# A change to a kernel

A Trainium2 kernel in Tile for eight cores. Each change is traced through the code before it is run; then its result is given, and at the end why.

## The inputs

From the reference program:

~~~python
kernel_name = 'mk_cond_seq_d2_seqx_r4_d69f15'
~~~

The reference program's inputs, by name, type and shape, before any split over the cores:

~~~text
x: bfloat16 [16, 256, 256]
cond_1024: bfloat16 [16, 256]
condB_cfgscale: bfloat16 [16]
L0_cond_norm_in_w: bfloat16 [256]
L0_cond_pre_w: bfloat16 [256, 256]
L0_cond_harm_w: bfloat16 [256, 16]
L0_cond_harm_b: bfloat16 [256]
L0_cond_style_w: bfloat16 [256, 256]
L0_cond_merge_w: bfloat16 [256, 512]
L0_cond_merge_b: bfloat16 [256]
L0_cond_ffn_w1: bfloat16 [1024, 256]
L0_cond_ffn_b1: bfloat16 [1024]
L0_cond_ffn_w2: bfloat16 [256, 1024]
L0_cond_ffn_b2: bfloat16 [256]
L0_cond_norm_out_w: bfloat16 [256]
L1_cond_W_ada: bfloat16 [256, 256]
L1_cond_b_ada: bfloat16 [256]
L1_cond_ln1_g: bfloat16 [256]
L1_cond_ln1_b: bfloat16 [256]
L1_cond_Wqkv: bfloat16 [3072, 256]
L1_cond_qn_g: bfloat16 [64]
L1_cond_qn_b: bfloat16 [64]
L1_cond_kn_g: bfloat16 [64]
L1_cond_kn_b: bfloat16 [64]
L1_cond_Wout: bfloat16 [256, 1024]
L1_cond_mlp_g: bfloat16 [256]
L1_cond_mlp_b: bfloat16 [256]
L1_cond_Wgate: bfloat16 [8, 256]
L1_cond_fc1s: bfloat16 [8, 1024, 256]
L1_cond_b1s: bfloat16 [8, 1024]
L1_cond_fc2s: bfloat16 [8, 256, 1024]
L1_cond_b2s: bfloat16 [8, 256]
~~~

## The kernel

This version passes the check below. Parts that the changes do not touch are left out, as marked.

~~~python
import numpy as np
import ml_dtypes
import concourse.bass as bass
from concourse import mybir
from concourse.libnrt import ArmIdentity, get_fabric
F32 = mybir.dt.float32
F16 = mybir.dt.float16
BF = mybir.dt.bfloat16
AF = mybir.ActivationFunctionType
OP = mybir.AluOpType
AX = mybir.AxisListType
ENG = mybir.EngineType
GROUPS = [list(range(8))]
CORES = ("core_a", "core_b", "hbm")
NPASS = 6
CAP = 96
NPC = 4
LAG = 8
RATE = 1
ND = 1
PACE = (1, 1, 1, 2, 2, 3)
def input_shard_spec():
    return {
        "x": (CORES, None, None),
        "cond_1024": (CORES, None),
        "condB_cfgscale": (CORES,),
        "L1_cond_fc1s": (CORES, None, None),
        "L1_cond_fc2s": (CORES, None, None),
        "L0_cond_ffn_w1": (CORES, None),
        "L0_cond_ffn_w2": (None, CORES),
        "L1_cond_Wout": (None, CORES),
    }
def _bf(a):
    return np.ascontiguousarray(a).astype(ml_dtypes.bfloat16)
def _consts():
    p = np.arange(128)
    ident = np.eye(128, dtype=np.float32)
    cent = np.eye(128, dtype=np.float32) - (p[:, None] // 64 == p[None, :] // 64) / 64.0
    T = 256
# ... lines 40 to 68 left out
    maskr = ((p % 16)[:, None] == np.arange(16)[None, :]).astype(np.float16)
    return _bf(cb1), _bf(cb2), _bf(selT.reshape(16, -1)), np.ascontiguousarray(cf), np.ascontiguousarray(maskr)
def kernel(tc, ins, outs):
    nc = tc.nc
    out = outs[0]
    PE, ACT, DVE, POOL, SP = nc.tensor, nc.scalar, nc.vector, nc.gpsimd, nc.sync
# ... lines 75 to 80 left out
    with tc.sbuf_pool(name="keep", bufs=1) as kp:
        def K(shape, dt, name):
            return kp.tile(shape, dt, name=name)
        CB1 = K([128, cb1_np.shape[1]], BF, "CB1")
        CB2 = K([128, cb2_np.shape[1]], BF, "CB2")
        CF = K([128, cf_np.shape[1]], F32, "CF")
        MR = K([128, 16], F16, "MR")
        b2all = K([8, 256], BF, "b2all")
        EXPO = K([128, 3], F32, "EXPO")
        E6, E5, ONE = EXPO[:, 0:1], EXPO[:, 1:2], EXPO[:, 2:3]
        VB = K([128, 24], F32, "VB")
        B1S = K([128, 64], F32, "B1S")
        tok = K([128, 4, 264], F32, "tok")
        gme = K([128, 8, 4], F32, "gme")
        gmx = K([128, 8, 4], F32, "gmx")
        gm = gme[:].rearrange("p e n -> p n e")
        WALL = K([128, 8, 4096], BF, "WALL")
        tokn = K([128, 4, 256], BF, "tokn")
        IDB, ONES, HST = CB1[:, 0:128], CB1[:, 640:768], CB1[0:16, 768:1024]
        FOLD = CB1[:, 128:640].rearrange("p (k t) -> p k t", k=2)
        CENT, TRI = CB2[:, 0:128], CB2[:, 128:256]
        SEL = CB2[:, 256:416]
        IOTAB = CB2[:, 416 : 416 + CAP]
        IDF, THR0, CPS, STEP = CF[:, 0:128], CF[:, 128:129], CF[:, 129 : 129 + NPASS], CF[:, 129 + NPASS : 129 + 2 * NPASS]
        SLOT = CF[0:CAP, 129 + 2 * NPASS : 130 + 2 * NPASS]
        B1, B2, BADA, LG, LB, MG, MLB = VB[:, 0:8], VB[:, 8:10], VB[:, 10:12], VB[:, 12:14], VB[:, 14:16], VB[:, 16:18], VB[:, 18:20]
        QB = VB[:, 20:21]
        fpool = tc.sbuf_pool(name="fr", bufs=1)
        fp = fpool.__enter__()
        fwork = tc.sbuf_pool(name="fw", bufs=2)
        wk = [fwork.__enter__()]
        front = tc.psum_pool(name="ps", bufs=1)
        ps = front.__enter__()
        share = {
            "aTa": "a", "q0": "a", "aTb": "b", "q1": "b", "LA": "c", "k0": "c", "LB": "d", "k1": "d",
# ... lines 116 to 118 left out
        def T(shape, dt, name):
            return fp.tile(shape, dt, name=name, tag=share.get(name, name))
        def W(shape, dt, tag, bufs=None):
            return wk[0].tile(shape, dt, name=tag, tag=tag, bufs=bufs)
        def A(shape=(128, 512), dt=F32):
            return ps.tile(list(shape), dt, name="A", tag="A", bufs=6)
# ... lines 125 to 135 left out
        SELT = SELTt[:].rearrange("p (t m) -> p t m", t=16)
        xt = T([128, 4, 256], BF, "xt")
        def vec(eng, tile_, row, key, n):
            eng.dma_start(out=tile_[row : row + n, :], in_=ins[key][:].rearrange("(c p) -> c p", p=128))
        def row(eng, dst, key):
            eng.dma_start(out=dst, in_=ins[key][:].rearrange("(o d) -> o d", o=1))
        def load_w(eng, name, key, ot, inn, pat="(t p) i -> p t i"):
            t = T([128, ot, inn], BF, name)
            eng.dma_start(out=t[:], in_=ins[key].rearrange(pat, p=128))
            return t
        TABLE = "natural_log_exp_and_others"
        ACT.preload_act_table_set(TABLE)
# ... lines 148 to 150 left out
        for _ in range(6):
            PE.matmul(pe_up[:], lhsT=sE[:, 0:128], rhs=sE[:], start=True, stop=True)
        for t_ in wrow + [b2row, SELTt]:
            DVE.memset(t_[:], 0.0)
# ... lines 155 to 200 left out
        def evac(dst, src, eng=None, scale=None, bias=None):
# ... lines 202 to 204 left out
            if eng == "v":
# ... lines 206 to 209 left out
                elif scale is None:
                    DVE.tensor_scalar(dst, src, bias, None, OP.add)
                else:
                    DVE.tensor_scalar(dst, src, scale, bias, OP.mult, OP.add)
            else:
                if scale is None and bias is None:
                    ACT.copy(dst, src)
                else:
                    ACT.activation(dst, src, AF.Identity, bias=0.0 if bias is None else bias, scale=1.0 if scale is None else scale)
        def transpose_rows(dst, src, ot, kc, scale=None, rhs=None, t0=0, eng=None):
            step = 8 if rhs is None else 4
            for c in range(kc):
                for g in range(0, ot, step):
                    n = min(step, ot - g)
                    pt = A([128, n, 128], BF if rhs is None else F32)
                    for i in range(n):
                        blk = src[:, t0 + g + i, c * 128 : (c + 1) * 128]
                        if rhs is None:
                            PE.transpose(pt[:, i, :], blk, IDB)
                        else:
                            PE.matmul(pt[:, i, :], lhsT=blk, rhs=rhs, start=True, stop=True)
                    evac(dst[:, c, g * 128 : (g + n) * 128], pt[:].rearrange("p n o -> p (n o)"), eng, scale=None if scale is None else scale(c))
                    yield
        def transpose_cols(dst, src, kc):
            for g in range(0, kc, 4):
                n = min(4, kc - g)
                pt = A([128, n, 256], BF)
                for i in range(n):
                    for o in range(2):
                        PE.transpose(pt[:, i, o * 128 : (o + 1) * 128], src[:, o, (g + i) * 128 : (g + i + 1) * 128], IDB)
                evac(dst[:, g : g + n, 0:256], pt[:])
                yield
        def rsqrt(dst, src, eps_, op=OP.add, tmp=None):
            tmp = dst if tmp is None else tmp
            if op == OP.max:
                DVE.tensor_scalar(tmp, src, eps_, None, op)
                ACT.activation(tmp, tmp, AF.Ln)
            else:
                ACT.activation(tmp, src, AF.Ln, bias=(E6 if eps_ == 1e-6 else E5)[0 : tmp.shape[0], :])
            ACT.activation(dst, tmp, AF.Exp, scale=-0.5)
        DVE.memset(EXPO[:, 0:1], 1e-6)
        DVE.memset(EXPO[:, 1:2], 1e-5)
        DVE.memset(EXPO[:, 2:3], 1.0)
        XR = T([128, 2, 264], BF, "XR")
        WGT = XR[:, :, 256:264]
        DVE.memset(XR[:], 0.0)
        VA = T([128, 10], F32, "VA")
        COND, NIW, HB, NOW = VA[:, 0:4], VA[:, 4:6], VA[:, 6:8], VA[:, 8:10]
# ... lines 258 to 263 left out
        SH1 = T([128, 8, 520], BF, "SH1")
        SH2 = T([128, 8, 1032], BF, "SH2")
        condT = T([128, 2, 2], BF, "condT")
        tgb = T([128, 2, 2], BF, "tgb")
# ... lines 268 to 271 left out
        FS = T([128, 4096], BF, "FS")
        def prep_gate():
            ph = A([16, 256], BF)
            for o in range(2):
                PE.transpose(ph[:, o * 128 : (o + 1) * 128], harm[:, o, :], IDB)
            hwT = T([16, 256], BF, "hwT")
            DVE.tensor_copy(hwT[:], ph[:])
# ... lines 279 to 282 left out
            for c in range(2):
                PE.matmul(pg[:, c, :], lhsT=hwT[:, c * 128 : (c + 1) * 128], rhs=HST, start=True, stop=True)
            yield from transpose_rows(preT, pre_n, 2, 2, scale=lambda c: NIW[:, c : c + 1], eng="v")
            for c in range(2):
# ... lines 287 to 292 left out
        def prep_dir():
            yield from transpose_rows(styT, sty_n, 2, 2, eng="v")
            ptg = A([128, 2, 2], F32)
            for m in range(2):
                for c in range(2):
                    PE.matmul(ptg[:, m, :], lhsT=styT[:, c, m * 128 : (m + 1) * 128], rhs=condT[:, c, :], start=(c == 0), stop=(c == 1))
            DVE.tensor_copy(tgb[:], ptg[:])
            ACT.activation(tsqb[:], ptg[:], AF.Square)
            ACT.activation(sg[:], condT[:], AF.Exp, scale=-1.0)
            prep_xr()
            yield
        def prep_target():
            pts = A([128, 2], F32)
            for c in range(2):
                PE.matmul(pts[:], lhsT=ONES, rhs=tsqb[:, c, :], start=(c == 0), stop=(c == 1))
            rsqrt(rnt[:], pts[:], 1e-24, OP.max, rnt[:])
            DVE.tensor_scalar(cfgh[:], cfgb[:], 2.0, -2.0, OP.min, OP.max)
            DVE.tensor_scalar(cfgh[:], cfgh[:], 0.5, None, OP.mult)
            DVE.tensor_scalar(omc[:], cfgh[:], -1.0, 1.0, OP.mult, OP.add)
            DVE.scalar_tensor_tensor(rnt[:], rnt[:], -1.0, cfgh[:], OP.mult, OP.mult)
            yield
        def prep_row():
            for b in range(2):
                pr = A([1, 256], F32)
                for c in range(2):
                    PE.matmul(pr[:], lhsT=tgb[:, c, b : b + 1], rhs=mrgT[:, 2 + c, :], start=(c == 0), stop=(c == 1))
                ACT.copy(wrow[b][0:1, :], pr[:])
            yield
        def prep_xr():
            pw = A([128, 2, 8], BF)
            for c in range(2):
                PE.transpose(pw[:, c, :], wg_n[:, c * 128 : (c + 1) * 128], IDB[0:8, 0:8])
            for c in range(2):
                DVE.tensor_copy(XR[:, c, c * 128 : (c + 1) * 128], IDB)
            DVE.tensor_copy(XR[:, :, 256:264], pw[:])
        def prep_share():
            p1 = A([128, 4, 128], BF)
            for c in range(2):
                PE.transpose(p1[:, c, :], w1p[:, c * 128 : (c + 1) * 128], IDB)
            for o in range(2):
                PE.transpose(p1[:, 2 + o, :], w2p[:, o, :], IDB)
            for c in range(2):
                ACT.activation(OWN1[:, c * 128 : (c + 1) * 128], p1[:, c, :], AF.Copy, scale=NOW[:, c : c + 1])
            ACT.copy(OWN1[:, 256:512], p1[:, 2:4, :].rearrange("p n o -> p (n o)"))
            pg = A([128, 8], F32)
            for c in range(2):
# ... lines 339 to 341 left out
        def prep_share2():
            pq = A([128, 4, 128], F32)
            for i in range(2):
                for c in range(2):
                    PE.matmul(pq[:, 2 * i + c, :], lhsT=qkvp[:, i, c * 128 : (c + 1) * 128], rhs=CENT, start=True, stop=True)
            evac(OWN2[:, 0:512], pq[:].rearrange("p n o -> p (n o)"), "s")
            p2 = A([128, 4, 128], BF)
            for c in range(2):
                PE.transpose(p2[:, c, :], qkvp[:, 2, c * 128 : (c + 1) * 128], IDB)
            for o in range(2):
                PE.transpose(p2[:, 2 + o, :], wop[:, o, :], IDB)
            ACT.copy(OWN2[:, 512:1024], p2[:].rearrange("p n o -> p (n o)"))
            po = A([128, 8], F32)
            for c in range(2):
                PE.matmul(po[:], lhsT=wop[:, c, :], rhs=WGT[:, c, :], start=(c == 0), stop=(c == 1))
            DVE.tensor_copy(OWN2[:, 1024:1032], po[:])
            with tc.collective(replica_groups=GROUPS, shared_outs=[SH1[:], SH2[:]], sems=2) as cc:
                i0 = cc.remote_dma_broadcast_einops(SH1[:], OWN1[:], remote_sem=cc.sems[0], repeat="R p f -> S p R f")
                i1 = cc.remote_dma_broadcast_einops(SH2[:], OWN2[:], remote_sem=cc.sems[1], repeat="R p f -> S p R f")
                cc.wait_inc(cc.sems[0], i0, acquire=[SH1[:]])
                cc.wait_inc(cc.sems[1], i1, acquire=[SH2[:]])
            yield
        def prep_ffn():
            pvb = A([128, 22], BF)
            PE.transpose(pvb[:], vpb[:], IDB[0:22, 0:22])
            DVE.tensor_copy(VB[:, 0:22], pvb[:])
            b2c = T([128, 2], BF, "b2c")
            DVE.tensor_copy(b2c[:], B2)
            pb2 = A([1, 8], F32)
            for c in range(2):
                PE.matmul(pb2[:], lhsT=b2c[:, c : c + 1], rhs=WGT[:, c, :], start=(c == 0), stop=(c == 1))
            DVE.tensor_copy(b2row[0:1, 256:264], pb2[:])
            yield
        def prep_shift():
            DVE.tensor_scalar(sg[:], sg[:], 1.0, None, OP.add)
            DVE.reciprocal(sg[:], sg[:])
            sil = T([128, 2, 2], BF, "sil")
# ... lines 379 to 385 left out
            lbb = T([128, 2], F32, "lbb")
            DVE.tensor_tensor(lbb[:], LB, BADA, OP.add)
            for m in range(2):
                DVE.tensor_scalar(sh[:, m, :], psh[:, m, :], lbb[:, m : m + 1], None, OP.add)
            yield
        def prep_gains():
            v_ = SELTt[0:16, 0:1024].rearrange("p (a d) -> p a d", d=64)
            for i in range(2):
                DVE.tensor_tensor(v_, v_, gains[:, i : i + 1, :].broadcast_to([16, 16, 64]), OP.mult)
            DVE.tensor_scalar(VB[:, 22:23], QB, VB[:, 21:22], 0.125, OP.mult, OP.mult)
            yield
        def prep_out():
            pvc = A([128, 64], BF)
            PE.transpose(pvc[:], vpc[:], IDB[0:64, 0:64])
            DVE.tensor_copy(B1S[:], pvc[:])
            yield
        def prep_fs(q):
            pt = A([128, 8, 128], BF)
            for i in range(8):
                if q < 2:
                    PE.transpose(pt[:, i, :], f1_n[:, i, q * 128 : (q + 1) * 128], IDB)
                else:
                    PE.transpose(pt[:, i, :], f2_n[:, i % 2, ((q - 2) * 4 + i // 2) * 128 : ((q - 2) * 4 + i // 2 + 1) * 128], IDB)
            yield
            DVE.tensor_copy(FS[:, q * 1024 : (q + 1) * 1024], pt[:].rearrange("p n o -> p (n o)"))
            yield
        def prep_expert():
            with tc.collective(replica_groups=GROUPS, shared_outs=[WALL[:]], sems=1) as cc:
                i0 = cc.remote_dma_broadcast_einops(WALL[:], FS[:], remote_sem=cc.sems[0], repeat="R p f -> S p R f")
                cc.wait_inc(cc.sems[0], i0, acquire=[WALL[:]])
        def background():
            pv = A([128, 10], BF)
            PE.transpose(pv[:], vpa[:], IDB[0:10, 0:10])
            DVE.tensor_copy(VA[:], pv[:])
            DVE.tensor_copy(condT[:].rearrange("p c b -> p b c"), COND.rearrange("p (b c) -> p b c", b=2))
# ... lines 421 to 450 left out
        def fill(n):
            for _ in range(n):
                done.add(next(bg, "end"))
        def need(name):
            while name not in done:
                fill(1)
        QA, QBB, QC, QD = (T([128, 2, 2, 512], BF, n) for n in ("LA", "LB", "LC", "LD"))
# ... lines 458 to 461 left out
        HB_ = (slice(0, 256), slice(256, 512))
        def lead():
# ... lines 464 to 474 left out
            for c in range(2):
                for j in range(4):
                    PE.transpose(px[:, c, j * 128 : (j + 1) * 128], xt[:, j, c * 128 : (c + 1) * 128], IDB)
            evac(xT[:], px[:], "v")
            for b in range(2):
# ... lines 480 to 483 left out
                evac(fT[:, :, HB_[b]], pf[:], "v" if b else "s")
                if not b:
                    fill(1)
            need("gate")
# ... lines 488 to 504 left out
            sc = W([128, 512], F32, "sc", 1)
            oms = W([128, 512], BF, "oms", 1)
            for b in range(2):
                DVE.tensor_scalar(rg[:, HB_[b]], pqs[:, HB_[b]], 1e-24, None, OP.max)
# ... lines 509 to 515 left out
            for b in range(2):
                h = HB_[b]
                DVE.scalar_tensor_tensor(sc[:, h], pd[:, h], rnt[:, b : b + 1], rg[:, h], OP.mult, OP.mult)
                DVE.tensor_scalar(oms[:, h], sc[:, h], omc[:, b : b + 1], None, OP.add)
                DVE.tensor_tensor(u[:, :, h], gT[:, :, h], oms[:, h].rearrange("p (o t) -> p o t", o=1).broadcast_to([128, 2, 256]), OP.mult)
            need("target")
            for b in range(2):
                DVE.tensor_scalar(sE[0:1, HB_[b]], sc[0:1, HB_[b]], -1.0, cfgh[0:1, b : b + 1], OP.mult, OP.add)
            for m in range(2):
                for c in range(2):
# ... lines 526 to 532 left out
            for m in range(2):
                PE.matmul(pr[:], lhsT=ONES, rhs=ysq[:, m, :], start=(m == 0), stop=(m == 1))
            ry = W([128, 512], BF, "oms", 1)
            ryf = W([128, 512], F32, "rg", 1)
            for b in range(2):
# ... lines 538 to 556 left out
        ZR = T([128, 2, 8, 2, 2, 1], F32, "ZR")
        redo = {}
        late = []
        def chain(b):
            x1, st, mv = (T([128, 2, w], F32, f"{n}{b}") for n, w in (("x1", 264), ("st", 6), ("mv", 2)))
            r1 = T([128, 2], F32, f"r1{b}")
            hn = T([128, 2, 256], BF, f"hn{b}")
            for n in range(2):
                pn = A([128, 264], F32)
                tt = slice(b * 256 + n * 128, b * 256 + (n + 1) * 128)
                PE.matmul(pn[:], lhsT=ONES, rhs=b2row[:], start=True, stop=False)
                for c in range(2):
                    PE.matmul(pn[:], lhsT=xT[:, c, tt], rhs=XR[:, c, :], start=False, stop=False)
# ... lines 570 to 574 left out
                DVE.bn_aggr(mv[:, n, :], st[:, n, :])
                evac(x1[:, n, :], pn[:], "s")
            rsqrt(r1[:], mv[:, :, 1], 1e-5)
            for n in range(2):
                DVE.tensor_scalar(hn[:, n, :], x1[:, n, 0:256], mv[:, n, 0:1], r1[:, n : n + 1], OP.subtract, OP.mult)
            yield 1
            hT = T([128, 2, 256], BF, f"hT{b}")
            phn = A([128, 2, 256], BF)
            for c in range(2):
                for n in range(2):
                    PE.transpose(phn[:, c, n * 128 : (n + 1) * 128], hn[:, n, c * 128 : (c + 1) * 128], IDB)
            for c in range(2):
                evac(hT[:, c, :], phn[:, c, :], "v", scale=LG[:, c : c + 1], bias=sh[:, c, b : b + 1])
            yield 1
            qh = T([128, 8, 256], BF, f"q{b}")
            kh = T([128, 8, 256], BF, f"k{b}")
            def qk(tp):
                return (qh if tp < 4 else kh)[:, 2 * (tp % 4) : 2 * (tp % 4) + 2, :]
            pvar = [None, None]
            sqs = []
            rB = [T([128, 256], BF, f"rB{i}{b}") for i in range(2)]
            def variance(tp):
                j = tp // 4
                if tp % 4 == 0:
                    pvar[j] = ps.tile([128, 256], F32, name="V", tag="V", bufs=2)
                for i in range(2):
                    t = 2 * (tp % 4) + i
                    PE.matmul(pvar[j][:], lhsT=SEL[:, 30 - 2 * t : 158 - 2 * t], rhs=sqs[tp][:, i, :], start=(t == 0), stop=(t == 7))
                if tp % 4 == 3:
                    rBf = W([128, 256], F32, "rBf", 1)
                    rsqrt(rB[j][:], pvar[j][:], 1e-5, tmp=rBf[:])
            def scale_pair(tp):
                pb = A([128, 2, 256])
                for i in range(2):
                    PE.matmul(pb[:, i, :], lhsT=SELT[:, 2 * tp + i, :], rhs=rB[tp // 4][:], start=True, stop=True)
                v_ = qk(tp)
                DVE.tensor_tensor(v_, pb[:], v_, OP.mult)
                if tp < 4:
                    DVE.tensor_scalar(v_, v_, VB[:, 22:23], None, OP.add)
            for tp in range(8):
                wo_ = 0 if tp < 4 else 256
                pq = A([128, 2, 256])
                for i in range(2):
                    m = (tp % 4) * 2 + i
                    for c in range(2):
                        PE.matmul(pq[:, i, :], lhsT=SH2[:, m, wo_ + c * 128 : wo_ + (c + 1) * 128], rhs=hT[:, c, :], start=(c == 0), stop=(c == 1))
                evac(qk(tp), pq[:], "s")
                sq = W([128, 2, 256], BF, "sq", 4)
# ... lines 623 to 631 left out
            variance(6)
            vS = T([128, 2, 16, 66], BF, f"vS{b}")
            POOL.memset(vS[:, :, :, 64:66], 1.0)
            for n in range(2):
                for hf in range(2):
                    pvv = A([128, 8, 64], F32)
                    for c in range(2):
                        PE.matmul(pvv[:].rearrange("p (r h) d -> p r (h d)", r=4), lhsT=hT[:, c, n * 128 : (n + 1) * 128], rhs=SH2[:, 4 * hf : 4 * hf + 4, 512 + c * 128 : 640 + c * 128], start=(c == 0), stop=(c == 1))
                    evac(vS[:, n, hf * 8 : (hf + 1) * 8, 0:64], pvv[:])
                    if not n:
                        if not hf:
                            variance(7)
                        else:
                            scale_pair(1)
                    else:
                        if not hf:
                            scale_pair(4)
                        else:
                            scale_pair(5)
                    yield 1
            oS = T([128, 2, 1024], BF, f"oS{b}")
            Ps = {}
            oT = T([128, 8, 256], BF, f"oT{b}")
            pw_ = []
            def flip_oT(t0):
                pt = A([128, 2, 256], BF)
                for t in range(2):
                    for n in range(2):
                        PE.transpose(pt[:, t, n * 128 : (n + 1) * 128], oS[:, n, (t0 + t) * 128 : (t0 + t + 1) * 128], IDB)
                evac(oT[:, t0 : t0 + 2, :], pt[:], "v" if t0 % 4 else "s")
            def project(t0):
                for n in range(2):
                    if t0 == 0:
                        pw_.append(A([128, 264], F32) if b else ps.tile([128, 264], F32, name="V", tag="V", bufs=2))
                    for t in range(t0, t0 + 2):
                        PE.matmul(pw_[n][:], lhsT=oT[:, t, n * 128 : (n + 1) * 128], rhs=SH2[:, t, 768:1032], start=(t == 0), stop=(t == 7))
            def attend(t):
                s = [A([128, 2, 256]) for _ in range(2)]
                for mt in range(2):
                    for hh in range(2):
                        PE.matmul(
                            s[hh][:, mt, :],
                            lhsT=kh[hh * 64 : hh * 64 + 64, t, mt * 128 : (mt + 1) * 128],
                            rhs=qh[hh * 64 : hh * 64 + 64, t, :],
                            start=True, stop=True,
                        )
                P = W([128, 2, 2, 256], BF, "P", 5)
                for hh in range(2):
                    ACT.activation(P[:, hh], s[hh][:], AF.Exp)
                Ps[t] = P
            def weigh(t):
                P = Ps[t]
                po = A([128, 2, 2, 66], F32)
                for nt in range(2):
                    for hh in range(2):
                        for mt in range(2):
                            PE.matmul(
                                po[:, nt, hh, :],
                                lhsT=P[:, hh, mt, nt * 128 : (nt + 1) * 128],
                                rhs=vS[:, mt, 2 * t + hh, :],
                                start=(mt == 0), stop=(mt == 1),
                            )
                rz = ZR[:, b, t]
                DVE.reciprocal(rz, po[:, :, :, 64:65])
                for nt in range(2):
                    DVE.tensor_tensor(
                        oS[:, nt, t * 128 : (t + 1) * 128].rearrange("p (h d) -> p h d", h=2),
                        po[:, nt, :, 0:64], rz[:, nt].broadcast_to([128, 2, 64]), OP.mult)
            for t in range(8):
                attend(t)
                if t < 2:
                    scale_pair(t + 2)
                    scale_pair(t + 6)
                yield 1
                if t:
                    weigh(t - 1)
                    yield 1
            for t0 in (0, 2, 4):
                flip_oT(t0)
            weigh(7)
            if b:
                zin = W([128, 64], F32, "sc", 1)
                zc = T([128, 1], BF, "zc")
                zv = ZR[:].rearrange("p b t n h o -> p (b t n h o)")
                DVE.tensor_scalar(zin[:], zv, 1e-20, None, OP.is_ge)
                DVE.scalar_tensor_tensor(zin[:], zv, 1e20, zin[:], OP.is_le, OP.mult, accum_out=zc[:])
            yield 1
            def residual():
                for n in range(2):
                    DVE.tensor_tensor(tok[:, 2 * b + n, 256:264], pw_[n][:, 256:264], x1[:, n, 256:264], OP.add)
                if b:
                    late[:] = [(pw_[n], x1) for n in range(2)]
                    return
                for n in range(2):
                    DVE.tensor_tensor(tok[:, n, 0:256], pw_[n][:, 0:256], x1[:, n, 0:256], OP.add)
                token_stats(0)
                token_stats(1)
            project(0)
            project(2)
            flip_oT(6)
            if b:
                pzc = A([1, 1])
                PE.matmul(pzc[:], lhsT=zc[:], rhs=ONES[:, 0:1], start=True, stop=True)
                DVE.tensor_copy(zint[:], pzc[:])
            project(4)
            project(6)
            residual()
            def exact():
                for h in range(16):
                    t, r = h // 2, slice(h % 2 * 64, h % 2 * 64 + 64)
                    for n in range(2):
                        s = A([128, 256])
                        PE.matmul(s[:], lhsT=qh[r, t, n * 128 : (n + 1) * 128], rhs=kh[r, t, :], start=True, stop=True)
                        m = W([128, 1], F32, "xm")
                        DVE.tensor_reduce(m[:], s[:], AX.X, OP.max)
                        DVE.tensor_scalar(m[:], m[:], -1.0, None, OP.mult)
                        P = W([128, 256], BF, "jk")
                        ACT.activation(P[:], s[:], AF.Exp, bias=m[:])
                        pt = A([128, 2, 128], BF)
                        for i in range(2):
                            PE.transpose(pt[:, i, :], P[:, i * 128 : (i + 1) * 128], IDB)
                        PT = W([128, 2, 128], BF, "oms", 1)
                        ACT.copy(PT[:], pt[:])
                        po = A([128, 66])
                        for i in range(2):
                            PE.matmul(po[:], lhsT=PT[:, i, :], rhs=vS[:, i, h, :], start=(i == 0), stop=(i == 1))
                        rz = W([128, 1], F32, "xz")
                        DVE.reciprocal(rz[:], po[:, 64:65])
                        DVE.tensor_scalar(oS[:, n, h * 64 : h * 64 + 64], po[:, 0:64], rz[:], None, OP.mult)
                for t0 in (0, 2, 4, 6):
                    flip_oT(t0)
                pw_.clear()
                for t0 in (0, 2, 4, 6):
                    project(t0)
                residual()
            redo[b] = exact
            yield 1
        def gating():
            def rest(n):
                DVE.tensor_tensor(tok[:, 2 + n, 0:256], late[n][0][:, 0:256], late[n][1][:, n, 0:256], OP.add)
            L = tok[:, :, 256:264]
            token_scale(0)
            token_norm(0, POOL, 0, 1)
            mx = W([128, 4, 1], F32, "mx", 1)
            DVE.tensor_reduce(mx[:], L, AX.X, OP.max)
            ge = W([128, 4, 8], F32, "ge", 1)
            DVE.tensor_tensor(ge[:], L, mx[:].broadcast_to([128, 4, 8]), OP.subtract)
            ACT.activation(ge[:], ge[:], AF.Exp)
            gs = W([128, 4, 1], F32, "gs", 1)
            rest(0)
            DVE.tensor_reduce(gs[:], ge[:], AX.X, OP.add)
            DVE.reciprocal(gs[:], gs[:])
            DVE.tensor_tensor(gm, ge[:], gs[:].broadcast_to([128, 4, 8]), OP.mult)
            POOL.tensor_copy(gmx[:], gme[:])
            rest(1)
            token_stats(2)
            token_stats(3)
            token_norm(0, DVE, 1, 2)
        zint = K([1, 1], mybir.dt.int32, "zint")
        tst = K([128, 4, 6], F32, "tst")
        tmv = K([128, 4, 2], F32, "tmv")
        trs = K([128, 4], F32, "trs")
        def token_stats(n):
            DVE.bn_stats(tst[:, n, :], tok[:, n, 0:256])
            DVE.bn_aggr(tmv[:, n, :], tst[:, n, :])
        def token_scale(b):
            tb = slice(2 * b, 2 * b + 2)
            rsqrt(trs[:, tb], tmv[:, tb, 1], 1e-5)
        def token_norm(b, eng=DVE, lo=0, hi=2):
            for n in range(2 * b + lo, 2 * b + hi):
                eng.tensor_scalar(tokn[:, n, :], tok[:, n, 0:256], tmv[:, n, 0:1], trs[:, n : n + 1], OP.subtract, OP.mult)
        order = tc.manual_schedule(engines={ENG.PE, ENG.Activation, ENG.DVE})
        order.__enter__()
        lead()
        c0, c1 = chain(0), chain(1)
        ahead = behind = 0
        live0 = live1 = True
        next(c0)
        next(c1)
        next(c0)
        next(c1)
        while live0 or live1:
            if live0:
                u = next(c0, "end")
                live0 = u != "end"
                ahead += u == 1
                fill(RATE)
            if (ahead >= LAG or not live0) and live1:
                live1 = next(c1, "end") != "end"
                ahead -= 1
                behind += 1
                fill(RATE)
        need("expert")
        order.__exit__(None, None, None)
        good = nc.values_load(zint[:], min_val=0, max_val=8192)
        with tc.If(good > 8191, preferred_fallthrough_block=True) as cmp:
            with tc.manual_schedule(engines={ENG.PE, ENG.Activation, ENG.DVE}):
                gating()
        with cmp.Else():
            for b in range(2):
                redo[b]()
            gating()
        order = tc.manual_schedule(engines={ENG.PE, ENG.Activation, ENG.DVE})
        order.__enter__()
        token_scale(1)
        front.__exit__(None, None, None)
        fwork.__exit__(None, None, None)
        fpool.__exit__(None, None, None)
        with (
            tc.sbuf_pool(name="bk", bufs=1, reuse_waits="tile") as bp,
            tc.sbuf_pool(name="bw", bufs=2, reuse_waits="tile") as bw,
            tc.psum_pool(name="pt", bufs=1, reuse_waits="tile") as pq2,
        ):
            wk[0] = bw
            def Q(shape, dt=F32):
                return pq2.tile(list(shape), dt, name="Q", tag="Q", bufs=3)
            def T(shape, dt, name):
                return bp.tile(shape, dt, name=name)
            VT = T([128, 8, 4], F32, "VT")
            VR = T([128, 4, 8, 16], F32, "VR")
            THR = T([128, 8], F32, "THR")
            every = T([128, 8, 4, 256], BF, "every")
            wal = [WALL[:, e] for e in range(8)]
            with tc.collective(replica_groups=GROUPS, shared_outs=[VT[:], THR[:], every[:]], sems=2 + NPC) as cc:
                i0 = cc.remote_dma_broadcast_einops(VT[:], gmx[:], remote_sem=cc.sems[0], rearrange="R P S F -> S P R F")
                def bank(i, shape=(128, 2, 256)):
                    return pq2.tile(list(shape), F32, name=f"acc{i}", tag=f"acc{i}", bufs=1)
                y0 = bank(0)
                V16 = bank(1, (128, 512))
                tokT = T([128, 2, 512], BF, "tokT")
                yd = [[(y0, 0), (y0, 1)]]
                def H():
                    return pq2.tile([128, 512], F32, name="H", tag="H", bufs=3)
                def token_flip(b):
                    pt = Q([128, 2, 256], BF)
                    for c in range(2):
                        for n in range(2):
                            PE.transpose(pt[:, c, n * 128 : (n + 1) * 128], tokn[:, 2 * b + n, c * 128 : (c + 1) * 128], IDB)
                    for c in range(2):
                        evac(tokT[:, c, HB_[b]], pt[:, c, :], "s", scale=MG[:, c : c + 1], bias=MLB[:, c : c + 1])
                def hidden(e, g, b, m0, nm):
                    ph_ = H()
                    for i in range(nm):
                        for c in range(2):
                            PE.matmul(ph_[:, i * 256 : (i + 1) * 256], lhsT=wal[e][:, c * 1024 + (m0 + i) * 128 : c * 1024 + (m0 + i + 1) * 128], rhs=tokT[:, c, HB_[b]], start=(c == 0), stop=(c == 1))
                    for i in range(nm):
                        ACT.activation(g[:, m0 + i, HB_[b]], ph_[:, i * 256 : (i + 1) * 256], AF.Gelu_apprx_tanh, bias=B1S[:, e * 8 + m0 + i : e * 8 + m0 + i + 1])
                def outer(e, g, n, k):
                    t_, i_ = yd[e][n]
                    PE.matmul(t_[:, i_, :], lhsT=g[:, k, n * 128 : (n + 1) * 128], rhs=wal[e][:, 2048 + k * 256 : 2048 + (k + 1) * 256], start=(k == 0), stop=(k == 7))
                def dense():
                    g = T([128, 8, 512], BF, "gd")
                    for m in range(0, 8, 2):
                        hidden(0, g, 0, m, 2)
                        yield
                    for m in range(0, 8, 2):
                        hidden(0, g, 1, m, 2)
                        yield
                        for k in range(4):
                            outer(0, g, m // 4, (m % 4) * 2 + k)
                        yield
                    y1 = pq2.tile([128, 2, 256], F32, name="H", tag="H", bufs=3)
                    yd[0] += [(y1, 0), (y1, 1)]
                    for n in (2, 3):
                        for k in range(8):
                            outer(0, g, n, k)
                            if k % 4 == 3:
                                yield
                dn = dense()
                def pace(n):
                    for _ in range(n):
                        next(dn, None)
# ... lines 904 to 916 left out
                for k in range(NPASS):
# ... lines 918 to 921 left out
                    pc = Q([128, 16])
                    PE.matmul(pc[:], lhsT=cnt[:].broadcast_to([128, 128]), rhs=MR[:], start=True, stop=True)
                    jn = W([128, 16], F32, "jn")
                    DVE.scalar_tensor_tensor(base[:, k + 1 : k + 2], base[:, k : k + 1], part[:, k : k + 1], CPS[:, k : k + 1], OP.add, OP.add)
                    DVE.scalar_tensor_tensor(jn[:], pc[:], 512.0, STEP[:, k : k + 1].broadcast_to([128, 16]), OP.is_ge, OP.mult, accum_out=part[:, k + 1 : k + 2])
                DVE.tensor_tensor(thr[:], base[:, NPASS : NPASS + 1], part[:, NPASS : NPASS + 1], OP.add)
                i1 = cc.remote_dma_broadcast_einops(THR[:], thr[:], remote_sem=cc.sems[1], repeat="R p f -> S p (R f)")
                cc.wait_inc(cc.sems[1], i1, acquire=[THR[:]])
# ... lines 930 to 935 left out
                ppos = Q([128, 4, 8])
                PE.matmul(ppos[:], lhsT=TRI, rhs=mskb[:], start=True, stop=False)
                for n in range(1, 4):
                    PE.matmul(ppos[:, n:4], lhsT=ONES, rhs=mskb[:, 0 : 4 - n], start=False, stop=(n == 3))
# ... lines 940 to 947 left out
                def stage_s(e, pos=pos):
                    S = W([128, 4, CAP], BF, "S1", 4)
                    DVE.tensor_tensor(S[:], IOTAB.rearrange("p (o s) -> p o s", o=1).broadcast_to([128, 4, CAP]), pos[:, :, e : e + 1].broadcast_to([128, 4, CAP]), OP.is_equal)
                    Ss[e] = S
                def stage_t(e):
                    ST = W([CAP, 512], BF, "ST", 4)
                    DVE.tensor_scalar(ST[:], posB[:, e], SLOT, None, OP.is_equal)
                    STs[e] = ST
                def stage_a(e, pos=pos, flip=False):
                    if e not in Ss:
                        stage_s(e, pos)
                    S = Ss[e]
# ... lines 960 to 964 left out
                    for c in range(2):
                        DVE.tensor_scalar(xs[:, c, :], px_[:, c, :], MG[:, c : c + 1], MLB[:, c : c + 1], OP.mult, OP.add)
                    xsT[e] = xs
                    if not flip:
                        return
                    pst = Q([CAP, 4, 128], BF)
                    for n in range(4):
                        PE.transpose(pst[:, n, :], S[:, n, :], IDB)
                    ST = W([CAP, 512], BF, "ST", 4)
                    ACT.copy(ST[:], pst[:].rearrange("p n t -> p (n t)"))
                    STs[e] = ST
                def stage_b(e):
                    g = W([128, 8, CAP], BF, "hg", 2)
                    for hf in range(2):
                        ph_ = pq2.tile([128, 4, CAP], F32, name="H", tag="H", bufs=3)
                        for i in range(4):
                            m = hf * 4 + i
                            for c in range(2):
                                PE.matmul(ph_[:, i, :], lhsT=wal[e][:, c * 1024 + m * 128 : c * 1024 + (m + 1) * 128], rhs=xsT[e][:, c, :], start=(c == 0), stop=(c == 1))
                        hb = W([128, 4, CAP], F32, "hb", 2)
                        DVE.tensor_tensor(hb[:], ph_[:], B1S[:, e * 8 + hf * 4 : e * 8 + hf * 4 + 4].rearrange("p (m o) -> p m o", o=1).broadcast_to([128, 4, CAP]), OP.add)
                        ACT.activation(g[:, hf * 4 : hf * 4 + 4, :], hb[:], AF.Gelu_apprx_tanh)
                    hg[e] = g
                def stage_c(e):
                    py_ = Q([CAP, 257])
                    for k in range(8):
                        PE.matmul(py_[:, 0:256], lhsT=hg[e][:, k, :], rhs=wal[e][:, 2048 + k * 256 : 2048 + (k + 1) * 256], start=(k == 0), stop=(k == 7))
                    for n in range(4):
                        PE.matmul(py_[:, 256:257], lhsT=Ss[e][:, n, :], rhs=gmb[:, n, e : e + 1], start=(n == 0), stop=(n == 3))
                    wsl = W([CAP, 1], F32, "wsl", 2)
                    DVE.tensor_copy(wsl[:], py_[:, 256:257])
                    Y = W([CAP, 256], BF, "Y", 2)
                    evac(Y[:], py_[:, 0:256], "v" if e % 2 else "s", scale=wsl[:])
                    return Y
                def stage_d(e, Y, window=0):
                    if window:
                        for i in range(2):
                            pm = Q([128, 2, 256])
                            for n in range(2):
                                PE.matmul(pm[:, n, :], lhsT=STs[e][:, (2 * i + n) * 128 : (2 * i + n + 1) * 128], rhs=Y[:], start=True, stop=True)
                            DVE.tensor_tensor(tok[:, 2 * i : 2 * i + 2, 0:256], tok[:, 2 * i : 2 * i + 2, 0:256], pm[:], OP.add)
                        return
                    for n in range(4):
                        PE.matmul(acc[n // 2][:, n % 2, :], lhsT=STs[e][:, n * 128 : (n + 1) * 128], rhs=Y[:], start=False, stop=(e == 7 and n % 2 == 1))
                def every_token(lo, hi):
                    for e in range(ND):
                        for n in range(lo, hi):
                            t_, i_ = yd[e][n]
                            yb = W([128, 256], BF, "yb", 4)
                            ACT.activation(yb[:], t_[:, i_, :], AF.Identity, scale=gmm[:, n, e : e + 1])
                            POOL.tensor_tensor(tok[:, n, 0:256], tok[:, n, 0:256], yb[:], OP.add)
                ppT = Q([8, 4, 128], BF)
                for n in range(4):
                    PE.transpose(ppT[:, n, :], pos[:, n, :], IDB)
                posT = T([8, 4, 128], BF, "posT")
                ACT.copy(posT[:], ppT[:])
                posB = T([CAP, 8, 512], BF, "posB")
                posD = tc.dram_tile([8, 512], BF, name="posD")
# ... lines 1023 to 1030 left out
                for n in range(4):
                    PE.transpose(pgm[:, n, :], gmb[:, n, :], IDB)
                gmT = T([8, 4, 128], BF, "gmT")
                ACT.copy(gmT[:], pgm[:])
                every_token(0, 2)
                pace(1)
# ... lines 1037 to 1040 left out
                Y = None
                for e in range(ND, 8):
# ... lines 1043 to 1049 left out
                    if e == 6:
                        crowd = nc.values_load(zint[:], min_val=0, max_val=512)
                    if e + 2 < 8:
                        stage_a(e + 2)
# ... lines 1054 to 1061 left out
                    if e == ND + 1:
# ... lines 1063 to 1068 left out
                        DVE.tensor_reduce(most[:], ptot[:, ND:8], AX.X, OP.max)
                        DVE.tensor_copy(zint[:], most[0:1, :])
                order.__exit__(None, None, None)
                def window(w):
                    posw = W([128, 4, 8], BF, "posw")
                    DVE.tensor_scalar(posw[:], posf[:], -1.0 * CAP * w, None, OP.add)
                    for e in range(ND, 8):
                        stage_s(e, posw)
                        stage_a(e, flip=True)
                        stage_b(e)
                        stage_d(e, stage_c(e), w)
                FO = T([128, 4, 256], BF, "FO")
                def total():
                    for n in range(4):
                        DVE.tensor_tensor(FO[:, n, :], acc[n // 2][:, n % 2, :], tok[:, n, 0:256], OP.add)
                with tc.If(crowd > CAP, preferred_fallthrough_block=False) as cmp:
                    window(1)
                    with tc.If(crowd > 2 * CAP):
                        for w in range(2, 6):
                            window(w)
                    total()
                with cmp.Else():
                    total()
                per = 4 // NPC
# ... lines 1093 to 1119 left out
~~~

## The check

Each version is built for the chip and then run in the instruction-level simulator with its race detector on. The run must end, and the outputs must be finite and agree with the reference within bounds. A version can fail by a data race, a semaphore race, a deadlock, NaN or inf, wrong values, a read of memory that it has not written, or a refusal by the build. The simulator fills memory that was never written with NaN and refuses most reads of bytes that still belong to an earlier tile. Tile gives a tile its slot at its first write; tiles of one tag take their slots in the order in which the code first writes them, while other ready work may be reordered; a deadlock over slots is found when the kernel is built.

## Change 1, to the kernel above

~~~diff
--- before.py
+++ after.py
@@ -736,38 +736,56 @@
             project(4)
             project(6)
             residual()
-            def exact():
-                for h in range(16):
-                    t, r = h // 2, slice(h % 2 * 64, h % 2 * 64 + 64)
+            vH = vS[:].rearrange("p i (t h) d -> p i t h d", h=2)
+            def V(shape, dt=F32):
+                return ps.tile(shape, dt, name="V", tag="V", bufs=2)
+            def exact(t):
+                kx = W([128, 256], BF, "xk", 1)
+                qx = W([128, 256], BF, "xq", 1)
+                DVE.tensor_copy(kx[:], kh[:, t, :])
+                DVE.tensor_copy(qx[:], qh[:, t, :])
+                for h in range(2):
+                    r = slice(h * 64, h * 64 + 64)
                     for n in range(2):
-                        s = A([128, 256])
-                        PE.matmul(s[:], lhsT=qh[r, t, n * 128 : (n + 1) * 128], rhs=kh[r, t, :], start=True, stop=True)
+                        s = V([128, 256])
+                        PE.matmul(s[:], lhsT=qx[r, n * 128 : (n + 1) * 128], rhs=kx[r, :], start=True, stop=True)
                         m = W([128, 1], F32, "xm")
                         DVE.tensor_reduce(m[:], s[:], AX.X, OP.max)
                         DVE.tensor_scalar(m[:], m[:], -1.0, None, OP.mult)
                         P = W([128, 256], BF, "jk")
                         ACT.activation(P[:], s[:], AF.Exp, bias=m[:])
-                        pt = A([128, 2, 128], BF)
+                        pt = V([128, 2, 128], BF)
                         for i in range(2):
                             PE.transpose(pt[:, i, :], P[:, i * 128 : (i + 1) * 128], IDB)
                         PT = W([128, 2, 128], BF, "oms", 1)
                         ACT.copy(PT[:], pt[:])
-                        po = A([128, 66])
+                        po = V([128, 66])
                         for i in range(2):
-                            PE.matmul(po[:], lhsT=PT[:, i, :], rhs=vS[:, i, h, :], start=(i == 0), stop=(i == 1))
+                            PE.matmul(po[:], lhsT=PT[:, i, :], rhs=vH[:, i, t, h, :], start=(i == 0), stop=(i == 1))
                         rz = W([128, 1], F32, "xz")
                         DVE.reciprocal(rz[:], po[:, 64:65])
-                        DVE.tensor_scalar(oS[:, n, h * 64 : h * 64 + 64], po[:, 0:64], rz[:], None, OP.mult)
-                for t0 in (0, 2, 4, 6):
-                    flip_oT(t0)
-                pw_.clear()
-                for t0 in (0, 2, 4, 6):
-                    project(t0)
-                residual()
-            redo[b] = exact
+                        DVE.tensor_scalar(oX[:, n, h * 64 : h * 64 + 64], po[:, 0:64], rz[:], None, OP.mult)
+                pt = V([128, 2, 128], BF)
+                for n in range(2):
+                    PE.transpose(pt[:, n, :], oX[:, n, :], IDB)
+                PT = W([128, 2, 128], BF, "oms", 1)
+                ACT.copy(PT[:], pt[:])
+                for n in range(2):
+                    pw = V([128, 264], F32)
+                    PE.matmul(pw[:], lhsT=PT[:, n, :], rhs=SH2[:, t, 768:1032], start=True, stop=True)
+                    DVE.tensor_tensor(x1[:, n, :], x1[:, n, :], pw[:], OP.add)
+            oX = T([128, 2, 128], BF, f"oX{b}")
+            def settle():
+                DVE.tensor_copy(tok[:, 2 * b : 2 * b + 2, :], x1[:])
+                if not b:
+                    token_stats(0)
+                    token_stats(1)
+            redo[b] = exact, settle
             yield 1
         def gating():
             def rest(n):
+                if not late:
+                    return
                 DVE.tensor_tensor(tok[:, 2 + n, 0:256], late[n][0][:, 0:256], late[n][1][:, n, 0:256], OP.add)
             L = tok[:, :, 256:264]
             token_scale(0)
@@ -823,13 +841,17 @@
                 fill(RATE)
         need("expert")
         order.__exit__(None, None, None)
-        good = nc.values_load(zint[:], min_val=0, max_val=8192)
-        with tc.If(good > 8191, preferred_fallthrough_block=True) as cmp:
+        good = nc.values_load(zint[:], min_val=0, max_val=9999)
+        with tc.If(good > 9000, preferred_fallthrough_block=True) as cmp:
             with tc.manual_schedule(engines={ENG.PE, ENG.Activation, ENG.DVE}):
                 gating()
         with cmp.Else():
+            with tc.For_i(0, 8, 1) as t:
+                for b in range(2):
+                    redo[b][0](t)
+            late.clear()
             for b in range(2):
-                redo[b]()
+                redo[b][1]()
             gating()
         order = tc.manual_schedule(engines={ENG.PE, ENG.Activation, ENG.DVE})
         order.__enter__()
~~~

### Trace

1. The diff in order:
   - `vH` is a view of `vS`, split as `(t h)`.
   - `V(...)` makes PSUM tiles under the existing tag `V`, bufs 2.
   - `exact()` becomes `exact(t)` for one head pair. It adds tags `xk` and `xq`, uses `V` in place of `A`, writes `oX`, and adds the projection into `x1`.
   - `oX` is a new `[128, 2, 128]` BF tile per `b`.
   - `settle()` copies `x1` to `tok` and takes stats for `b` = 0.
   - `redo[b]` becomes a pair of functions, and `rest` returns when `late` is empty.
   - The branch test changes from 8191 to 9000, and `max_val` from 8192 to 9999.
   - The Else gains `For_i(0, 8, 1)`, `late.clear()` and the settle calls.

2. Which branch runs? `zv` has 2·8·2·2 = 64 entries per partition. `zc` counts those with `is_ge` 1e-20 and `is_le` 1e20, so it is at most 64, which bf16 holds exactly. `PE.matmul(pzc[:], lhsT=zc[:], rhs=ONES[:, 0:1]...)` sums 128 partitions, giving 64·128 = 8192 at most. `good > 9000` is therefore never true, and the Else runs on every core. The loaded value 8192 lies within `max_val=9999`. The verdict thus rests on the Else path, which healthy data did not reach before. That path is meant to compute the same attention, so a correct result is still possible.

3. Is `x1` still the residual without attention when the loop begins? It is written by `evac(x1[:, n, :], pn[:], "s")`. The fast `residual()` only reads `x1` and writes `tok` or `late`. The loop adds with `DVE.tensor_tensor(x1[:, n, :], x1[:, n, :], pw[:], OP.add)`. Eight trips add eight head pairs once each. `pw` has 264 columns, as `x1` does, so the gate columns 256:264 are included. The fast result already in `tok` is overwritten, not added. No double count arises.

4. Loop trips by hand.
   - At t = 0, `kx` and `qx` take `kh[:, 0, :]` and `qh[:, 0, :]`, 128 partitions by 256. For h = 0, r = 0:64; for h = 1, r = 64:128. `s` is queries n by 256 keys, with both operands starting on the same partition.
   - `vH[:, i, t, h, :]` is old head 2t + h, so t = 0 gives heads 0 and 1, t = 4 gives 8 and 9, and t = 7 gives 14 and 15, which is the last of 16.
   - Attention in the fast path uses `vS[:, mt, 2 * t + hh, :]` and the same partition halves of `kh` and `qh`, so the pairing agrees.
   - Column 64 of `vS` is one from `POOL.memset(vS[:, :, :, 64:66], 1.0)`, hence `po[:, 64:65]` is the softmax sum.

5. Is the projection the right way round? `oX[:, n, h*64:...]` is tokens by 128 dims. Its transpose gives `pt[:, n, :]` as dims by tokens, copied to `PT`. The product with `SH2[:, t, 768:1032]` is tokens by 264, contracting 128 dims. `project` does the same with `oT[:, t, ...]` and the same SH2 block. Both n and both h write `oX`, so all 256 columns are written before the two transposes read them. Adding in fp32 SBUF rather than in PSUM changes only rounding.

6. Does tag `V` deadlock or meet stale readers? Per (h, n) the order is s, pt, po with two slots.
   - s in slot 0 and pt in slot 1. po needs s gone; s is last read by the Exp that produces `P`, which precedes pt's transposes. The next s needs pt gone, which `ACT.copy(PT[:], pt[:])` gives. The next pt needs po gone, which the `tensor_scalar` into `oX` gives.
   - At the tail, pt follows the last po, pw0 takes that po's slot after `oX` is written, and pw1 takes pt's slot after the copy.
   - One trip has 2·(12 + 3) = 30 tiles. No tile waits for a later one.
   - Older holders were `pvar`, read by `rsqrt`, and `pw_` of `b` = 0, whose last reads are in `residual()`. Those come before the branch. 6 `A` + 2 `V` fill 8 banks as before, and `[128, 264]` F32 is 1056 bytes, under one bank.

7. Do the SBUF work tiles close? `oms` has one slot: `PT` is consumed by the po matmuls before the next `ACT.copy` writes its successor. `xk` and `xq` have one slot each; `b` = 1 waits for the matmuls of `b` = 0. `xm`, `jk` and `xz` take the pool's two. Growth is 512 + 512 bytes for `xk` and `xq` plus 2·512 for `oX`, so 2 KiB. The whole total cannot be formed, because tiles sit in the left-out lines; this stays a small open risk.

8. Are the runtime offsets legal? `t` enters the free dimension only: `kh[:, t, :]`, `qh[:, t, :]`, `vH[:, i, t, h, :]` and `SH2[:, t, 768:1032]`. The Trainium skill's SBUF page takes an operand's partitions from dim 0 alone; here dim 0 is static in all four. Steps of 256, 132 and 1032 elements keep bf16 alignment, and t ends at 7 of 8. The stationary operands are static tiles `qx` and `PT`. VectorE instructions have at most one tensor input from PSUM: `x1` plus `pw`, or `po` with `rz` in SBUF. PSUM writes come only from TensorE.

9. Python names: is `oX` read before it is bound? `exact` is a closure, and `oX = T(...)` runs before `redo[b]` is called. `T` there is still the front `T`, with the back pool's version defined later. `wk[0]` is still the front work pool when the loop is traced. `vH` is taken after `vS` was written.

10. `late` across the branches: the If body is traced first, with `late` holding the `pw_` tiles of `b` = 1. `late.clear()` runs while the Else is traced, so only the Else's `rest` becomes empty. In the Else, `settle` writes `tok[:, 2:4, :]` whole, gates included, before `L` is reduced. `token_stats(0)` and `(1)` come from settle of `b` = 0, and `(2)` and `(3)` from `gating`. `token_scale(0)` then has its `tmv`, and `token_scale(1)` after the branch has its own.

11. Does the loop's back edge clash with pending work? The back edge drains, joins all engines, then resets semaphores. All cores enter the Else by step 2, and `need("expert")` traces the WALL broadcast before the branch, so no core's send is waiting behind another core's loop. The order between trips for `x1`, `oX`, `kx` and the `V` banks comes from that full barrier. The loop stands outside a `manual_schedule`, since `order.__exit__` precedes it.

12. Weighing: no finite error was found in indices, counts or residual handling, and no slot cycle. The riskiest new access is the loop-carried `x1` update, closed by the fp32 add on one engine and the back-edge barrier. Smaller doubts are 2 KiB of SBUF, and a conditional holding a loop followed by pools with `reuse_waits="tile"`. The forecast is a pass, with the slower branch always taken.

Verdict before the run: it passes the check (chance of passing: 66 in 100).

### Result

The version passed the check.

## Why change 1 passed

A near version deadlocked:

~~~text
concourse.bass_interp.DeadlockException: Deadlock detected!
Tile A_1447 (needed by I-1431, BassTileLoopBlock from kernel.py::847) is waiting for a slot of tag 'A' (without tag= or offset=, a tile's tag is its name) of pool 'ps' (bufs=6); only 2 of that tag's slots are held (by A_1362, A_1365), but this control-flow block can't start until as many are free as its body uses.
If the tiles on a line above must be live at the same time, raise bufs= for their tag or give some of them another tag.
Core 0 deadlocked waiting for tile slot A_1447 (space=PSUM, bytes=262144, tag=Some("A_ps_117")) in instruction I-1431
[cut]
~~~

From that version to this one:

~~~diff
--- before.py
+++ after.py
@@ -738,4 +738,6 @@
             residual()
             vH = vS[:].rearrange("p i (t h) d -> p i t h d", h=2)
+            def V(shape, dt=F32):
+                return ps.tile(shape, dt, name="V", tag="V", bufs=2)
             def exact(t):
                 kx = W([128, 256], BF, "xk", 1)
@@ -746,5 +748,5 @@
                     r = slice(h * 64, h * 64 + 64)
                     for n in range(2):
-                        s = A([128, 256])
+                        s = V([128, 256])
                         PE.matmul(s[:], lhsT=qx[r, n * 128 : (n + 1) * 128], rhs=kx[r, :], start=True, stop=True)
                         m = W([128, 1], F32, "xm")
@@ -753,10 +755,10 @@
                         P = W([128, 256], BF, "jk")
                         ACT.activation(P[:], s[:], AF.Exp, bias=m[:])
-                        pt = A([128, 2, 128], BF)
+                        pt = V([128, 2, 128], BF)
                         for i in range(2):
                             PE.transpose(pt[:, i, :], P[:, i * 128 : (i + 1) * 128], IDB)
                         PT = W([128, 2, 128], BF, "oms", 1)
                         ACT.copy(PT[:], pt[:])
-                        po = A([128, 66])
+                        po = V([128, 66])
                         for i in range(2):
                             PE.matmul(po[:], lhsT=PT[:, i, :], rhs=vH[:, i, t, h, :], start=(i == 0), stop=(i == 1))
@@ -764,5 +766,5 @@
                         DVE.reciprocal(rz[:], po[:, 64:65])
                         DVE.tensor_scalar(oX[:, n, h * 64 : h * 64 + 64], po[:, 0:64], rz[:], None, OP.mult)
-                pt = A([128, 2, 128], BF)
+                pt = V([128, 2, 128], BF)
                 for n in range(2):
                     PE.transpose(pt[:, n, :], oX[:, n, :], IDB)
@@ -770,5 +772,5 @@
                 ACT.copy(PT[:], pt[:])
                 for n in range(2):
-                    pw = A([128, 264], F32)
+                    pw = V([128, 264], F32)
                     PE.matmul(pw[:], lhsT=PT[:, n, :], rhs=SH2[:, t, 768:1032], start=True, stop=True)
                     DVE.tensor_tensor(x1[:, n, :], x1[:, n, :], pw[:], OP.add)
~~~

The break could most easily come at the loop's entry, over PSUM slots. For `b` = 1, `project` takes its accumulators from tag A (`A([128, 264], F32) if b else ps.tile(... tag="V" ...)`). `residual()` keeps both in `late`, because `rest(n)` in the If arm still reads them. Two of the six A slots therefore stay held across the branch.

The near version drew `s`, `pt`, `po` and `pw` from A inside `For_i`. Its message gives the deciding rule: the loop block "can't start until as many are free as its body uses", with 2 slots held, by A_1362 and A_1365. These are likely the two `late` tiles, since the message does not name their lines. Their release follows accesses in the conditional, which cannot end before its own loop runs.

`V` removes the clash. The loop then asks for two V slots. Their earlier users, `pvar` and the `b` = 0 `pw_`, are last read in `rsqrt` and in the `b` = 0 `residual()`, both before the branch. Inside a trip at most two V tiles are needed at once.

The old `exact()` also used A under the Else, but unrolled, with no loop block that had to start, and that kernel passes the check; no message here shows how an If arm claims slots. With 8192 as the largest count and `good > 9000`, this run took the Else.

On a chip. No chip run of this version is shown, and a pass in the simulator leaves that open.

The trace in hindsight. The forecast was right. 

Step 6 decided it: it lists the V holders that come before the branch and follows the two slots through a trip. The recount agrees: 4·3 + 1 + 2 = 15 tiles per `b`, 30 per trip. It does not state the whole-block slot rule, and step 10 notes that `late` holds `pw_` tiles without saying that for `b` = 1 they occupy tag A.

Step 11 rests partly on left-out `background` lines for where "expert" is issued. The pass settles step 7's 2 KiB and step 12's doubt over a loop in a conditional followed by `reuse_waits="tile"` pools, for the simulator. The If arm was not run.

To carry over. When unrolled code becomes a Tile loop inside a conditional arm, check, for each pool tag its body uses, which tiles are still held for reads in either arm. Per the message, as many slots of a tag as the loop's body uses must be free before it starts, where the body's tiles of that tag are all made inside it, as here.
